# A change to a kernel

A Trainium2 kernel in raw Bass. Each change is traced through the code before it is run; then its result is given, and at the end why.

## The inputs

The reference program's inputs, by name, type and shape:

~~~text
L0_attn_hidden_states: float32 [4, 2048, 256]
L0_attn_in_proj_w: float32 [1024, 256]
L0_attn_conv_w: float32 [512, 4]
L0_attn_conv_b: float32 [512]
L0_attn_x_proj_w: float32 [96, 512]
L0_attn_dt_proj_w: float32 [512, 64]
L0_attn_dt_proj_b: float32 [512]
L0_attn_A_log: float32 [512, 16]
L0_attn_D_param: float32 [512]
L0_attn_out_proj_w: float32 [256, 512]
L0_ffn_wqkv: float32 [2, 256, 1536]
L0_ffn_q_scale: float32 [2, 64]
L0_ffn_k_scale: float32 [2, 64]
L0_ffn_wo: float32 [2, 512, 256]
L0_ffn_ln_g: float32 [2, 256]
L0_ffn_ln_b: float32 [2, 256]
L0_ffn_w1: float32 [2, 256, 1364]
L0_ffn_b1: float32 [2, 1364]
L0_ffn_w2: float32 [2, 682, 256]
L0_ffn_b2: float32 [2, 256]
L1_attn_Wq: float32 [256, 256]
L1_attn_bq: float32 [256]
L1_attn_Wk: float32 [256, 256]
L1_attn_bk: float32 [256]
L1_attn_Wv: float32 [256, 256]
L1_attn_bv: float32 [256]
L1_attn_gamma: float32 [256]
L1_attn_beta: float32 [256]
L1_ffn_gate_w: float32 [64, 256]
L1_ffn_gate_b: float32 [64]
L1_ffn_w1: float32 [64, 176, 256]
L1_ffn_w2: float32 [64, 256, 176]
L1_ffn_w3: float32 [64, 176, 256]
L1_ffn_ws1: float32 [352, 256]
L1_ffn_ws2: float32 [256, 352]
L1_ffn_ws3: float32 [352, 256]
~~~

## The kernel

This version passes the check below. Parts that the changes do not touch are left out, as marked.

~~~python
from contextlib import ExitStack
import numpy as np
import concourse.bass as bass
from concourse import mybir
from concourse.alu_op_type import AluOpType as ALU
F32 = mybir.dt.float32
BF16 = mybir.dt.bfloat16
I32 = mybir.dt.int32
ACT = mybir.ActivationFunctionType
AX = mybir.AxisListType
P = 128
B, L, D = 4, 2048, 256
T = B * L
NT = T // P
WPB = L // P
CH = 512
CT = CH // P
NC = T // CH
# ... lines 19 to 23 left out
HID = int(D * 4 * 2 / 3)
# ... lines 25 to 30 left out
SLOTS = 70
NS = 5
DI, NST, WC, R = 512, 16, 4, 64
Q = DI // P
CPB = L // CH
# ... lines 36 to 46 left out
BJ = -(-HID // NJ)
# ... lines 48 to 54 left out
def program(nc, A, out, book):
# ... lines 56 to 65 left out
    def rows(stage, slot, n, shift=0):
        at = (stage * SLOTS + slot) * P + shift
        return xs[at:at + n, :]
# ... lines 69 to 91 left out
    def sb(name, shape, dt=F32):
        return ctx.enter_context(nc.sbuf_tensor(name + tag, shape, dt))
    def ps(name, cols):
        return ctx.enter_context(nc.psum_tensor(name + tag, [P, cols], F32))
    def sem(name):
        return nc.alloc_semaphore(name + tag)
    return sb, ps, sem
def setup(nc, ctx, A, rows, tabs, ident, identb, mhalf, zrow):
    sb, ps, sem = allocators(nc, ctx)
# ... lines 101 to 104 left out
        sem(n) for n in ("id0", "zrow", "tab_load", "ltab", "zeros", "tabs"))
    s_id1 = sem("id1")
    with nc.Block() as block:
        @block.gpsimd
        def _(pool):
            pool.memset(zrow[:], 0.0).then_inc(s_zrow, 1)
            pool.memset(mhalf[:], -0.5)
            pool.memset(ident[:], 0.0)
            pool.memset(identb[:], 0.0).then_inc(s_id0, 1)
            pool.wait_ge(s_id0, 1)
            for m in (ident, identb):
                pool.affine_select(out=m[:], in_=m[:], compare_op=ALU.not_equal, fill=1.0, base=0,
                                   pattern=[[-1, P]], channel_multiplier=1).then_inc(s_id1, 1)
        @block.vector
        def _(dve):
            dve.wait_ge(s_load, 16 * (1 + 6 * NL))
            for l in range(NL):
                dve.tensor_tensor(out=ltab[:, l], in0=base[:], in1=fac[:, l:l + 1, :].to_broadcast([P, WPB, 4 * DK]),
                                  op=ALU.mult).then_inc(s_ltab, 1)
        @block.sync
        def _(sp):
            sp.dma_start(base[:], A["c_rotary"].rearrange("w p c -> p w c")).then_inc(s_load, 16)
            for l in range(NL):
                for q, nm in enumerate(("L0_ffn_q_scale", "L0_ffn_k_scale")):
                    s = A[nm][l:l + 1, :]
                    o = 2 * q * DK
                    for dst, src in ((o, s), (o + DK, s[:, HK:DK]), (o + DK + HK, s[:, 0:HK])):
                        n = src.shape[1]
                        sp.dma_start(fac[:, l, dst:dst + n], src.to_broadcast([P, n])).then_inc(s_load, 16)
            sp.wait_ge(s_zrow, 1)
            for s in range(NS - 1):
                for b in range(B):
                    sp.dma_start(rows(s, tile_slot(b * WPB), 1, -1), zrow[0:1, :]).then_inc(s_zeros, 16)
            for l in range(NL):
                sp.wait_ge(s_ltab, l + 1)
                sp.dma_start(tabs[l * L:(l + 1) * L, :].rearrange("(w p) c -> p w c", p=P),
                             ltab[:, l]).then_inc(s_tabs, 16)
            sp.wait_ge(s_zeros, 16 * (NS - 1) * B)
            sp.wait_ge(s_tabs, 16 * NL)
def mamba(nc, ctx, A, rows, x_in, ssm_out, ident, mhalf):
    sb, ps, sem = allocators(nc, ctx)
    NG, BANKS, STEPS = 4, 4, Q * 4
    TILES = STEPS * 4
    dl_d = nc.dram_tensor("delta_rows", [2, DI, CH], F32).ap()
    du_d = nc.dram_tensor("drive_rows", [2, DI, CH], F32).ap()
    bc_d = nc.dram_tensor("bc_rows", [2, 2 * NST, CH], F32).ap()
    w_in = sb("w_in", [P, DH, 2 * DI])
    w_xp = sb("w_xp", [P, Q, R + 2 * NST])
    w_dt = sb("w_dt", [R, DI])
    w_out = sb("w_out", [P, Q, D])
    cw = sb("cw", [P, Q, WC])
    cb, dtb, dpar = (sb(n, [P, Q]) for n in ("cb", "dtb", "dpar"))
    am = sb("am", [P, Q, 4, NG])
    skipw = sb("skipw", [P, Q, P])
    taps = sb("taps", [P, Q, WC, P])
    fold = sb("fold", [P, 32])
    one = sb("one", [P, 1])
    xin = sb("xin", [P, CT, D])
    nst, nmv, nrs, nnb = sb("nst", [P, CT, 6]), sb("nmv", [P, CT, 2]), sb("nrs", [P, CT]), sb("nnb", [P, CT])
    xT = sb("mxT", [P, DH, CH])
# ... lines 165 to 174 stand in the diff
    p_acc = ps("p_acc", CH)
    p_f = [ps(f"p_f{k}", CH) for k in range(3)]
    s_win, s_w, s_x, s_sxn, s_st, s_bw = (sem("m_" + n) for n in ("win", "weights", "x", "sxn", "st", "bw"))
    s_rep, s_bcr = ([sem(f"m_{n}{k}") for k in range(2)] for n in ("rep", "bcr"))
    s_dw = [sem(f"m_dw{q}") for q in range(Q)]
    s_one, s_aexp, s_aneg, s_skipw, s_fold, s_taps = (
        sem("m_" + n) for n in ("one", "aexp", "aneg", "skipw", "fold", "taps"))
    s_nst, s_nmv, s_nva, s_nrs, s_nnb, s_nrm = (sem("m_" + n) for n in ("nst", "nmv", "nva", "nrs", "nnb", "nrm"))
    s_tr, s_inx, s_inz, s_xp, s_dt, s_ac, s_op = (sem("m_" + n) for n in ("tr", "inx", "inz", "xp", "dt", "ac", "op"))
# ... lines 184 to 193 stand in the diff
            def turn(f):
                pe.wait_ge(s_nrm, f + 1)
                for h, k in ((0, 2), (1, 0)):
                    if f > 0:
                        pe.wait_ge(s_zr, 4 * (f - 1) + 2 + h)
                    for j in range(CT):
                        ins = pe.transpose(p_f[k][:, j * P:(j + 1) * P], xin[:, j, h * P:(h + 1) * P], ident[:])
                ins.then_inc(s_tr, 1)
            def project(k, o, done):
                for h in range(DH):
                    ins = pe.matmul(p_f[k][:], w_in[:, h, o:o + P], xT[:, h], start=(h == 0), stop=(h == DH - 1))
                ins.then_inc(done, 1)
            def in_x(f, q):
                if q == 0:
                    pe.wait_ge(s_xT, f + 1)
                    if f > 0:
                        pe.wait_ge(s_zr, 4 * f)
                elif q == 3:
                    pe.wait_ge(s_xr, 4 * f + 1)
                project((q + 1) % 3, q * P, s_inx)
            def convolve(f, q):
                if q < 3:
                    pe.wait_ge(s_xr, 4 * f + q + 2)
                else:
                    pe.wait_ge(s_u, 4 * f + 1)
                for i in range(WC):
                    ins = pe.matmul(p_f[(q + 2) % 3][:], taps[:, q, i], xr[:, q, i:i + CH], start=(i == 0),
                                    stop=(i == WC - 1))
                ins.then_inc(s_cv, 1)
# ... lines 223 to 229 stand in the diff
                    pe.wait_ge(s_xd, f + 1)
                elif q == 3:
                    pe.wait_ge(s_rl, 4 * f + 1)
                pe.matmul(p_f[(q + 1) % 3][:], w_dt[:, q * P:(q + 1) * P], xd[0:R, :], start=True,
                          stop=True).then_inc(s_dt, 1)
            def out_proj(e, j):
                half = j // 2
                if j == 0:
                    pe.wait_ge(s_yz, 4 * e + 4)
                if j % 2 == 0:
                    if e + 2 < NC:
                        pe.wait_ge(s_rl, 4 * (e + 2) + 2 + half)
                    elif e + 2 == NC:
                        pe.wait_ge(s_zr, 4 * (NC - 1) + 2 + half)
                    else:
                        pe.wait_ge(s_so, 2 * e)
                for q in range(Q):
                    ins = pe.matmul(p_f[2 - 2 * half][:, (j % 2) * D:(j % 2 + 1) * D],
                                    sz[e % 2][:, q, j * P:(j + 1) * P], w_out[:, q, :], start=(q == 0), stop=(q == Q - 1))
                ins.then_inc(s_op, 1)
            def in_z(f, q):
                if q == 0:
                    pe.wait_ge(s_rl, 4 * f + 4)
                elif q == 3:
                    pe.wait_ge(s_zr, 4 * f + 1)
                elif f > 1:
                    pe.wait_ge(s_so, 2 * (f - 2) + q)
                else:
                    pe.wait_ge(s_rl, 4 * f + 1 + q)
                project((q + 1) % 3, DI + q * P, s_inz)
            def front(c, n):
                if n in (8, 9, 10, 11) and c > 0:
                    out_proj(c - 1, n - 8)
                f = c + 2 if n > 13 else c + 1
                if f < 0 or f >= NC:
                    return
                if n == 0:
                    in_x(f, 2)
                    in_x(f, 3)
                elif n in (1, 2, 3, 4):
                    convolve(f, n - 1)
                elif n == 5:
                    x_proj(f)
                elif n in (6, 7):
                    dt_proj(f, 2 * n - 12)
                    dt_proj(f, 2 * n - 11)
                elif n in (11, 12):
                    in_z(f, n - 11)
                elif n == 13:
                    in_z(f, 2)
                    in_z(f, 3)
                elif n == 14:
                    turn(f)
                elif n == 15:
                    in_x(f, 0)
                    in_x(f, 1)
            def add_states(c, q, g):
                s = (c * Q + q) * NG + g
# ... lines 288 to 295 stand in the diff
                ins.then_inc(s_ac, 1)
            pe.wait_ge(s_win, 16)
            for c in (-2, -1):
                if c == -1:
                    pe.wait_ge(s_w, 16 * WLOADS)
                    pe.wait_ge(s_taps, 1)
                for n in range(STEPS):
                    front(c, n)
            pe.wait_ge(s_skipw, 1)
            pe.wait_ge(s_fold, 1)
            for c in range(NC):
                for n in range(STEPS):
                    front(c, n)
                    add_states(c, n // NG, n % NG)
            for j in range(4):
                out_proj(NC - 1, j)
        @block.scalar
        def _(act):
            def norm(f):
                act.wait_ge(s_nnb, f + 1)
                for j in range(CT):
                    ins = act.activation(xin[:, j], xin[:, j], ACT.Identity, bias=nnb[:, j:j + 1],
                                         scale=nrs[:, j:j + 1])
                ins.then_inc(s_nrm, 1)
            def turn(f):
                if f > 0:
                    act.wait_ge(s_inz, 4 * f)
                act.wait_ge(s_tr, f + 1)
                act.activation(xT[:, 0], p_f[2][:], ACT.Copy)
                act.activation(xT[:, 1], p_f[0][:], ACT.Copy).then_inc(s_xT, 1)
            def in_x(f, q):
                if q == 0:
                    act.wait_ge(s_carry, f + 1)
                act.wait_ge(s_inx, 4 * f + q + 1)
                act.activation(xr[:, q, WC - 1:], p_f[(q + 1) % 3][:], ACT.Copy).then_inc(s_xr, 1)
            def in_z(f, q):
                if q == 0 and f > 1:
                    act.wait_ge(s_op, 4 * (f - 1))
# ... lines 334 to 345 stand in the diff
                act.activation(sz[c % 2][:], sz[c % 2][:], ACT.Silu).then_inc(s_sz, 1)
                act.preload_act_table_set("natural_log_exp_and_others")
            def x_proj(f):
                if f > 0:
                    act.wait_ge(s_dt, 4 * f)
                    act.wait_ge(s_bw, 16 * f)
                act.wait_ge(s_xp, f + 1)
                act.activation(xd[:], p_f[0][0:96, :], ACT.Copy).then_inc(s_xd, 1)
            def dt_proj(f, q):
                if f > 0:
                    act.wait_ge(s_dw[q], 32 * f)
                act.wait_ge(s_dt, 4 * f + q + 1)
                act.activation(ee[:, q], p_f[(q + 1) % 3][:], ACT.Abs, bias=dtb[:, q:q + 1])
                act.activation(dl[:, q], p_f[(q + 1) % 3][:], ACT.Relu, bias=dtb[:, q:q + 1]).then_inc(s_rl, 1)
            def softplus(f, half):
                m, e = 2 * f + half + 1, ee[:, 2 * half:2 * half + 2]
                act.wait_ge(s_rl, 4 * f + 2 * half + 2)
                act.activation(e, e, ACT.Exp, scale=-1.0).then_inc(s_ea, 1)
                act.wait_ge(s_ea, m)
                act.activation(e, e, ACT.Ln, bias=one[:]).then_inc(s_ln, 1)
            def out_proj(e, half):
                if half == 0 and e > 0:
                    act.wait_ge(s_st, 16 * e)
                act.wait_ge(s_op, 4 * e + 2 * half + 2)
                act.activation(so[:, 2 * half:2 * half + 2].rearrange("p j d -> p (j d)"), p_f[2 - 2 * half][:],
                               ACT.Copy).then_inc(s_so, 1)
            def front(c, n):
                if n == 2 and c >= 0:
                    silu_z(c)
                if n in (10, 12) and c > 0:
                    out_proj(c - 1, (n - 10) // 2)
                if n == 13 and c + 2 < NC:
                    norm(c + 2)
                f = c + 2 if n > 14 else c + 1
                if f < 0 or f >= NC:
                    return
                if n in (0, 1):
                    in_x(f, 2 * n)
                    in_x(f, 2 * n + 1)
                elif n in (3, 5):
                    silu_u(f, (n - 3) // 2)
                elif n == 6:
                    x_proj(f)
                elif n == 7:
                    dt_proj(f, 0)
                    dt_proj(f, 1)
                elif n == 8:
                    softplus(f, 0)
                    dt_proj(f, 2)
                elif n == 9:
                    dt_proj(f, 3)
                elif n == 10:
                    softplus(f, 1)
                elif n in (12, 13):
                    in_z(f, n - 12)
                elif n == 14:
                    in_z(f, 2)
                    in_z(f, 3)
# ... lines 404 to 413 stand in the diff
                if g == 0:
                    act.wait_ge(s_rep[use % 2], 128 * (use // 2 + 1))
                for j in range(4):
                    i = (use * NG + g) * 4 + j
                    if i >= BANKS:
                        save_last(i - BANKS)
                    act.activation(p_h[:, (i % BANKS) * CH:(i % BANKS + 1) * CH], dlrep[use % 2][:, j], ACT.Exp,
                                   scale=am[:, q, j, g:g + 1]).then_inc(s_ex, 1)
            for n in range(STEPS):
                front(-2, n)
            act.wait_ge(s_w, 16 * WLOADS)
            act.wait_ge(s_one, 1)
            for n in range(STEPS):
                front(-1, n)
                if n == 6:
                    act.activation(am[:], am[:], ACT.Exp).then_inc(s_aexp, 1)
            act.wait_ge(s_aneg, 1)
            for c in range(NC):
                for n in range(STEPS):
                    decay(c, n // NG, n % NG)
                    front(c, n)
            out_proj(NC - 1, 0)
            out_proj(NC - 1, 1)
        @block.vector
        def _(dve):
            def stats(c):
                dve.wait_ge(s_x, 16 * (c + 1))
                for j in range(CT):
                    ins = dve.bn_stats(nst[:, j], xin[:, j])
                ins.then_inc(s_nst, 1)
                dve.wait_ge(s_nst, c + 1)
                for j in range(CT):
                    ins = dve.bn_aggr(nmv[:, j], nst[:, j])
                ins.then_inc(s_nmv, 1)
                dve.wait_ge(s_nmv, c + 1)
                dve.tensor_scalar(nnb[:], nmv[:, :, 0], -1.0, None, ALU.mult)
                dve.tensor_scalar(nrs[:], nmv[:, :, 1], 1e-5, None, ALU.add).then_inc(s_nva, 1)
            def scan(i):
# ... lines 452 to 470 stand in the diff
                                  in1=crep[c % 2][:, s % NG], op=ALU.mult).then_inc(s_hc, 1)
            def gate(c, q):
                dve.wait_ge(s_sz, c + 1)
                dve.wait_ge(s_ac, (c * Q + q + 1) * NG)
                dve.tensor_tensor(out=sz[c % 2][:, q], in0=p_acc[:], in1=sz[c % 2][:, q], op=ALU.mult).then_inc(s_yz, 1)
            dve.memset(one[:], 1.0).then_inc(s_one, 1)
            stats(0)
            dve.wait_ge(s_w, 16 * WLOADS)
            for q in range(Q):
                for i in range(WC):
                    ins = dve.tensor_scalar(taps[:, q, i], ident[:], cw[:, q, i:i + 1], None, ALU.mult)
            ins.then_inc(s_taps, 1)
            stats(1)
            dve.tensor_reduce(fold[:], ident[:].rearrange("p (a m) -> p m a", a=4), AX.X, ALU.add).then_inc(s_fold, 1)
            for q in range(Q):
                ins = dve.tensor_scalar(skipw[:, q], ident[:], dpar[:, q:q + 1], None, ALU.mult)
            ins.then_inc(s_skipw, 1)
            dve.wait_ge(s_aexp, 1)
            dve.tensor_scalar(am[:], am[:], -1.0, None, ALU.mult).then_inc(s_aneg, 1)
            scan(0)
            for c in range(NC):
                for n in range(STEPS):
                    for j in range(4):
# ... lines 494 to 500 stand in the diff
                    if n == 5 and c + 2 < NC:
                        stats(c + 2)
            gate(NC - 1, Q - 1)
        @block.gpsimd
        def _(pool):
            def rstd(c):
                pool.wait_ge(s_nva, c + 1)
                pool.tensor_tensor(out=nrs[:], in0=nrs[:], in1=mhalf[:, 0:CT], op=ALU.pow).then_inc(s_nrs, 1)
                pool.wait_ge(s_nrs, c + 1)
                pool.tensor_tensor(out=nnb[:], in0=nnb[:], in1=nrs[:], op=ALU.mult).then_inc(s_nnb, 1)
            def carry(f):
                if f > 0:
                    pool.wait_ge(s_cv, 4 * f)
                if f % CPB == 0:
                    pool.memset(xr[:, :, 0:WC - 1], 0.0).then_inc(s_carry, 1)
# ... lines 516 to 526 stand in the diff
                if g == 0:
                    pool.wait_ge(s_rep[use % 2], 128 * (use // 2 + 1))
                if g == 0 and q == 0:
                    pool.wait_ge(s_bcr[c % 2], 128 * (c // 2 + 1))
                if s > 1:
                    pool.wait_ge(s_sc, 4 * (s - 1))
                pool.tensor_tensor(out=db[s % 2][:], in0=durep[use % 2][:],
                                   in1=brep[c % 2][:, g:g + 1, :].to_broadcast([P, 4, CH]),
                                   op=ALU.mult).then_inc(s_db, 1)
            carry(0)
            rstd(0)
            rstd(1)
# ... lines 539 to 552 stand in the diff
                if c > 0:
                    sp.wait_ge(s_tr, c)
                    sp.wait_ge(s_sxn, 16 * c)
                sp.dma_start(xin[:], tiles(x_in[c * CH:(c + 1) * CH, :])).then_inc(s_x, 16)
            def store_xn(c):
                sp.wait_ge(s_nrm, c + 1)
                sp.dma_start(tiles(rows(0, chunk_slot(c), CH)), xin[:]).then_inc(s_sxn, 16)
            def store_out(e):
                sp.wait_ge(s_so, 2 * e + 2)
                sp.dma_start(tiles(ssm_out[(e + 1) * CH:(e + 2) * CH, :]), so[:]).then_inc(s_st, 16)
            def spread_bc(f):
                k = f % 2
                sp.wait_ge(s_xd, f + 1)
# ... lines 566 to 572 stand in the diff
                        sp.dma_start(dst[32 * a:32 * a + 32].rearrange("p g t -> p (g t)"),
                                     bc_d[k, o + 4 * a:o + 4 * a + 4, :].rearrange("g t -> (g t)").unsqueeze(0)
                                     .to_broadcast([32, NG * CH])).then_inc(s_bcr[k], 16)
            def store_delta(f, q):
                sp.wait_ge(s_sp, 4 * f + q + 1)
                sp.dma_start(dl_d[f % 2, q * P:(q + 1) * P, :], dl[:, q]).then_inc(s_dw[q], 16)
                sp.wait_ge(s_du, 4 * f + q + 1)
                sp.dma_start(du_d[f % 2, q * P:(q + 1) * P, :], du[:, q]).then_inc(s_dw[q], 16)
            def spread_delta(c, q):
                use = c * Q + q
                if use > 1:
                    sp.wait_ge(s_ex, 16 * (use - 1))
                    sp.wait_ge(s_db, NG * (use - 1))
                sp.wait_ge(s_dw[q], 32 * (c + 1))
                for dst, src in ((dlrep, dl_d), (durep, du_d)):
                    for a in range(4):
                        sp.dma_start(dst[use % 2][32 * a:32 * a + 32], src[c % 2, q * P:(q + 1) * P, :].rearrange(
                            "(j p) t -> p j t", p=32)).then_inc(s_rep[use % 2], 16)
            load_x(0)
            sp.dma_start(w_in[:], A["L0_attn_in_proj_w"].rearrange("(c p) n -> p c n", p=P)).then_inc(s_win, 16)
            sp.dma_start(cw[:], A["L0_attn_conv_w"].rearrange("(q p) n -> p q n", p=P)).then_inc(s_w, 16)
            for dst, nm in ((cb, "L0_attn_conv_b"), (dtb, "L0_attn_dt_proj_b"), (dpar, "L0_attn_D_param")):
                for q in range(Q):
                    sp.dma_start(dst[:, q:q + 1], A[nm].unsqueeze(1)[q * P:(q + 1) * P, :]).then_inc(s_w, 16)
            sp.dma_start(w_xp[:], A["L0_attn_x_proj_w"].rearrange("(q p) n -> p q n", p=P)).then_inc(s_w, 16)
            sp.dma_start(w_dt[:], A["L0_attn_dt_proj_w"]).then_inc(s_w, 16)
            for a in range(4):
                sp.dma_start(am[32 * a:32 * a + 32].rearrange("p q j g -> p (q j) g"),
                             A["L0_attn_A_log"][:, 4 * a:4 * a + 4].rearrange("(r p) g -> p r g", p=32)).then_inc(s_w, 16)
            sp.dma_start(w_out[:], A["L0_attn_out_proj_w"].rearrange("(q p) n -> p q n", p=P)).then_inc(s_w, 16)
            store_xn(0)
            load_x(1)
            spread_bc(0)
            store_xn(1)
            store_delta(0, 0)
            spread_delta(0, 0)
            for q in (1, 2, 3):
                store_delta(0, q)
            for c in range(NC):
                spread_delta(c, 1)
                if c + 2 < NC:
                    load_x(c + 2)
                spread_delta(c, 2)
                if c + 1 < NC:
# ... lines 617 to 623 stand in the diff
                if c + 1 < NC:
# ... lines 625 to 630 stand in the diff
WLOADS = 20
def attention(nc, ctx, A, rows, tabs, l, ident, identb, mhalf, xb_d):
    sb, ps, sem = allocators(nc, ctx, f"_{l}")
    wqkv = sb("wqkv", [P, DH, 3 * INNER])
    wo = sb("wo", [P, INNER // P, D])
    hx = [sb(f"hx{k}", [P, D]) for k in range(2)]
    tab = [sb(f"tab{k}", [P, 4, DK]) for k in range(2)]
    mskb, msk = sb("mskb", [P, 2, 2 * P], BF16), sb("msk", [P, 2, 2 * P])
    res = [sb(f"res{k}", [P, D]) for k in range(2)]
    xo = [sb(f"xo{k}", [P, D]) for k in range(2)]
    hT = sb("hT", [P, DH, P])
    sq = sb("sq", [P, 2 * INNER])
    n2 = [sb(f"n2{k}", [P, 2 * H]) for k in range(2)]
    rn = [sb(f"rn{k}", [P, 2 * H]) for k in range(2)]
    qsc = [sb(f"qsc{u}", [P, H]) for u in range(RING)]
    rc, rsn = sb("rot_cos", [P, 2 * INNER]), sb("rot_sin", [P, 2 * INNER])
    qkT = [sb(f"qkT{u}", [P, 2 * INNER]) for u in range(RING)]
    vv = [sb(f"v{u}", [P, INNER]) for u in range(RING)]
    prob, probT = [sb(f"prob{h}", [P, H // 2, 2 * P]) for h in "AB"], sb("probT", [P, H // 2, 2, P])
    nb = sb("nb", [P, H])
    den = [sb(f"den{k}", [P, H]) for k in range(2)]
    rden = sb("rden", [P, H])
    o_sb, oT = sb("o_sb", [P, INNER]), sb("oT", [P, INNER])
    p_qk, p_v, p_s, p_t, p_o = (ps(n, w) for n, w in (
        ("p_qk", 2 * INNER), ("p_v", INNER), ("p_s", 2 * INNER), ("p_t", 2 * INNER), ("p_o", INNER)))
    ZR = 4
    NZ = NE * CAP // (ZR * P)
    slot_zeros = sb("slot_zeros", [P, ZR * EXT]) if l == 0 else None
    s_w, s_none, s_zeros, s_zeroed = (sem(n) for n in ("a_weights", "a_none", "a_zeros", "a_zeroed"))
    s_hx, s_tab, s_res, s_out = ([sem(f"a_{n}{k}") for k in range(2)] for n in ("hx", "tab", "res", "out"))
    s_hT, s_qk, s_v, s_qkT, s_oT, s_wo = (sem("a_" + n) for n in ("hT", "qk", "v", "qkT", "oT", "wo"))
    s_s, s_nb, s_exp, s_pt, s_pe, s_pa, s_pv = (
        [sem(f"a_{n}{h}") for h in "AB"] for n in ("s", "nb", "exp", "pt", "pe", "pa", "pv"))
    s_mskb, s_msk = sem("a_mskb"), sem("a_msk")
    s_hTe, s_sq, s_ve, s_qkTe, s_oTe = (sem("a_" + n) for n in ("hT_ev", "sq", "v_ev", "qkT_ev", "oT_ev"))
    s_rs, s_n2, s_n2c, s_rden, s_o, s_xo = (sem("a_" + n) for n in ("rs", "n2", "n2c", "rden", "o", "xo"))
    s_rn, s_rot, s_qsc, s_kn = (sem("a_" + n) for n in ("rn", "rot", "qsc", "kn"))
    qk4 = p_qk[:].rearrange("p (a h c) -> p a h c", a=2, h=H)
    rc4 = rc[:].rearrange("p (a h c) -> p a h c", a=2, h=H)
    rs4 = rsn[:].rearrange("p (a h c) -> p a h c", a=2, h=H)
    pf = [x[:].rearrange("p j c -> p (j c)") for x in prob]
    tf = probT[:].rearrange("p j w c -> p (j w c)")
    def head_at(half, j):
        return 4 * half + 2 * (j % 2) + j // 2
    with nc.Block() as block:
        @block.tensor
        def _(pe):
            def turn_in(f):
                pe.wait_ge(s_hx[f % 2], 32 * (f // 2 + 1))
                if f > 0:
                    pe.wait_ge(s_ve, f)
                for c in range(DH):
                    ins = pe.transpose(p_v[:, c * P:(c + 1) * P], hx[f % 2][:, c * P:(c + 1) * P], ident[:])
                ins.then_inc(s_hT, 1)
            def queries_keys(f):
                if f > 0:
# ... lines 687 to 706 left out
            def scores(t, half):
# ... lines 708 to 716 left out
                for a in range(2):
                    for w, there in enumerate((qkT[(t - 1) % RING], here)):
                        for g in range(2):
                            c = (2 * half + a) * P
                            at = ((2 * g + a) * 2 + w) * P
                            ins = pe.matmul(p_s[:, at:at + P], here[g * DK:(g + 1) * DK, c:c + P],
                                            there[g * DK:(g + 1) * DK, INNER + c:INNER + c + P],
                                            start=True, stop=True, skip_group_check=True)
# ... lines 725 to 737 left out
            def weighted_values(t, half):
# ... lines 739 to 744 left out
                for j in range(4):
                    h = head_at(half, j)
                    for w, u in enumerate(((t - 1) % RING, t % RING)):
                        ins = pe.matmul(p_o[:, h * DK:(h + 1) * DK], probT[:, j, w, :], vv[u][:, h * DK:(h + 1) * DK],
                                        start=(w == 0), stop=(w == 1), skip_group_check=True)
# ... lines 750 to 788 left out
        def _(act):
            def turn_out(t):
# ... lines 791 to 793 left out
                act.activation(oT[:], p_o[:], ACT.Copy).then_inc(s_oTe, 1)
            def turn_in(f):
# ... lines 796 to 798 left out
                act.activation(hT[:].rearrange("p c t -> p (c t)"), p_v[:, 0:D], ACT.Copy).then_inc(s_hTe, 1)
            def exps(t, half):
# ... lines 801 to 803 left out
                for j in range(4):
                    h = head_at(half, j)
                    ins = act.activation(prob[half][:, j], prob[half][:, j], ACT.Exp, bias=nb[:, h:h + 1], scale=-1.0,
                                         accum_out=den[t % 2][:, h:h + 1])
                ins.then_inc(s_exp[half], 1)
            def turn_prob(t, half):
# ... lines 810 to 814 left out
                act.activation(tf[:, 0:INNER], p_t[:, 0:INNER], ACT.Copy).then_inc(s_pa[half], 1)
            def turn_qk(f):
# ... lines 817 to 819 left out
                act.activation(qkT[f % RING][:], p_qk[:], ACT.Copy).then_inc(s_qkTe, 1)
# ... lines 821 to 825 left out
            def values(f):
# ... lines 827 to 829 left out
                act.activation(vv[f % RING][:], p_v[:], ACT.Copy).then_inc(s_ve, 1)
# ... lines 831 to 953 left out
        def _(sp):
            def load_tile(f):
# ... lines 956 to 962 left out
                at = (l * WPB + f % WPB) * P
                sp.dma_start(tab[k][:].rearrange("p a c -> p (a c)"), tabs[at:at + P, :]).then_inc(s_tab[k], 16)
# ... lines 965 to 986 left out
def gated(nc, ctx, A, rows, l, ident, mhalf):
    sb, ps, sem = allocators(nc, ctx, f"_{l}")
# ... lines 989 to 1007 left out
    with nc.Block() as block:
        @block.sync
        def _(sp):
            def load_h(c):
                if c > 1:
                    sp.wait_ge(s_norm, c - 1)
                for src, cols in ((0, slice(0, P)), (-1, slice(P, D))):
                    sp.dma_start(h[c % 2][:, :, cols],
                                 tiles(rows(2 * l + 1, chunk_slot(c), CH, src)[:, cols])).then_inc(s_h[c % 2], 16)
            sp.dma_start(w1[:], A["L0_ffn_w1"][l].rearrange("(c p) n -> p c n", p=P)).then_inc(s_w, 16)
            b1f = A["L0_ffn_b1"][l].unsqueeze(1)
            for j in range(NJ):
                n = BLK[j]
                sp.dma_start(w2[0:n, j, :], A["L0_ffn_w2"][l, j * BJ:j * BJ + n, :]).then_inc(s_w, 16)
                for q in range(2):
                    at = q * HID + j * BJ
                    sp.dma_start(b1[0:n, q, j:j + 1], b1f[at:at + n, :]).then_inc(s_w, 16)
# ... lines 1025 to 1083 left out
        def _(act):
            act.wait_ge(s_w, 16 * GLOADS)
            for c in range(NC):
                for j in range(NJ):
# ... lines 1088 to 1091 left out
                    act.activation(gg[k][0:n, :], p_g[k][0:n, :], ACT.Gelu, bias=b1[0:n, 1, j:j + 1]).then_inc(s_gelu, 1)
# ... lines 1093 to 1162 left out
def route(nc, ctx, A, rows, x_in, ssm_out, xb_d, x1_d, xn1_d, y_d, kv_d, ident, mhalf, zrow):
    sb, ps, sem = allocators(nc, ctx)
# ... lines 1165 to 1200 left out
    p_h = [ps(f"rp_h{k}", CH) for k in range(2)]
    lg = p_l[:, 0:CT * NE].rearrange("p (j e) -> p j e", j=CT)
    s_w, s_x, s_cs, s_sx1, s_sz, s_kvo, s_y0 = (
        sem("r_" + n) for n in ("weights", "x", "cs", "sx1", "sz", "kvo", "y0"))
    s_sxn, s_disp = ([sem(f"r_{n}{k}") for k in range(2)] for n in ("sxn", "disp"))
    s_tr, s_kp, s_ksum, s_kvsum, s_lg, s_pos, s_sp, s_z = (
# ... lines 1207 to 1210 left out
    s_lsum, s_lrec, s_sc, s_sb, s_m8, s_m6, s_mr, s_mkf, s_mb, s_ms, s_ma = (
# ... lines 1212 to 1217 left out
    with nc.Block() as block:
        @block.sync
        def _(sp):
# ... lines 1221 to 1246 left out
            for c in range(NC):
                u = c % CPB
# ... lines 1249 to 1258 left out
                if u == CPB - 1:
                    b = c // CPB
# ... lines 1261 to 1269 left out
        def _(pe):
# ... lines 1271 to 1296 left out
            def shared(c, j):
# ... lines 1298 to 1300 left out
                for q in range(2):
                    for f in range(DH):
                        ins = pe.matmul(p_h[q][0:n, :], ws13[:, f, q, o:o + n], xT[:, f, :], start=(f == 0),
                                        stop=(f == DH - 1))
                ins.then_inc(s_sp, 1)
# ... lines 1306 to 1314 left out
            def key_sums(c):
                u = c % CPB
                if u == 0 and c > 0:
                    pe.wait_ge(s_kvst, c // CPB)
                pe.wait_ge(s_ka, c + 1)
                for j in range(CT):
                    ins = pe.matmul(p_ks, ones[:], kg[:, j], start=(u == 0 and j == 0), stop=False, skip_group_check=True)
# ... lines 1322 to 1324 left out
                for j in range(CT):
                    for f in range(DH):
                        fs = slice(f * P, (f + 1) * P)
                        ins = pe.matmul(p_kv[:, fs], kr[:, j, fs], vg[:, j, fs], start=False,
                                        stop=(u == CPB - 1 and j == CT - 1 and f == DH - 1), skip_group_check=True)
# ... lines 1330 to 1354 left out
        def _(act):
            def front(f):
                act.wait_ge(s_x, 48 * (f + 1))
                act.activation(f0[:], f0[:], ACT.Silu).then_inc(s_sf, 1)
            def turn(f):
                if f > 0:
                    act.wait_ge(s_lg, f)
                    act.wait_ge(s_kp, 4 * f)
                    act.wait_ge(s_sp, NJS * f)
                act.wait_ge(s_tr, f + 1)
                act.activation(xT[:].rearrange("p f t -> p (f t)"), p_tr[:], ACT.Copy).then_inc(s_xT, 1)
            def keys(c):
# ... lines 1367 to 1369 left out
                for j in range(CT):
                    act.wait_ge(s_kp, 4 * c + j + 1)
                    act.activation(kg[:, j], p_k[j % 2][:, 0:D], ACT.Gelu).then_inc(s_kg, 1)
                    act.activation(vg[:, j], p_k[j % 2][:, D:2 * D], ACT.Copy).then_inc(s_vg, 1)
            def gate_scores(c):
                if c > 0:
                    act.wait_ge(s_sc, c)
                act.wait_ge(s_lsub, c + 1)
                act.activation(lex[:], lsub[:], ACT.Exp).then_inc(s_lex, 1)
            def shared(c, j):
# ... lines 1380 to 1382 left out
                act.wait_ge(s_sp, NJS * c + j + 1)
                act.activation(sg[0:n, :], p_h[0][0:n, :], ACT.Silu).then_inc(s_sg, 1)
            def shared_out(c):
# ... lines 1386 to 1388 left out
                act.activation(zs[:].rearrange("p j d -> p (j d)"), p_tr[:], ACT.Copy).then_inc(s_zs, 1)
# ... lines 1390 to 1402 left out
        def _(dve):
# ... lines 1404 to 1441 left out
            def key_sums(c):
                b = c // CPB
# ... lines 1444 to 1455 left out
            def choose(c):
# ... lines 1457 to 1462 left out
                dve.tensor_tensor(out=xe[k][:, :, D:D + NE], in0=lex[:], in1=each(lrec), op=ALU.mult).then_inc(s_sc, 1)
                dve.wait_ge(s_sc, c + 1)
# ... lines 1465 to 1509 left out
            def shared(c, j):
# ... lines 1511 to 1514 left out
                dve.tensor_tensor(out=sh[0:n, j], in0=p_h[1][0:n, :], in1=sg[0:n, :], op=ALU.mult).then_inc(s_sh, 1)
# ... lines 1516 to 1523 left out
            for c in range(NC):
# ... lines 1525 to 1532 left out
                if c % CPB == CPB - 1:
# ... lines 1534 to 1572 left out
def experts(nc, ctx, A, xb_d, y_d, ident):
    sb, ps, sem = allocators(nc, ctx)
# ... lines 1575 to 1587 left out
    with nc.Block() as block:
# ... lines 1589 to 1632 left out
        def _(act):
            for m in range(0, NE, 2):
                for e in (m, m + 1):
# ... lines 1636 to 1638 left out
                    act.activation(xT[e % 2][:].rearrange("p f t -> p (f t)"), p_t[e % 2][:, 0:D],
                                   ACT.Copy).then_inc(s_xT, 1)
                for e in (m, m + 1):
# ... lines 1642 to 1644 left out
                    act.activation(sg[e % 2][:].rearrange("p b t -> p (b t)"), p_g[e % 2][0:EB, 0:2 * P],
                                   ACT.Silu).then_inc(s_sg, 1)
# ... lines 1647 to 1683 left out
def final(nc, ctx, A, x1_d, xn1_d, y_d, kv_d, out_rows, ident, mhalf):
    sb, ps, sem = allocators(nc, ctx)
    xn, x1, ym = ([sb(f"{n}{k}", [P, CT, D]) for k in range(CPB)] for n in ("fxn", "fx1", "fym"))
# ... lines 1687 to 1702 left out
    s_xn, s_x1, s_ym = ([sem(f"f_{n}{k}") for k in range(CPB)] for n in ("xn", "x1", "ym"))
# ... lines 1704 to 1709 left out
    with nc.Block() as block:
        @block.sync
        def _(sp):
            def loads(f):
                k, rowsf = f % CPB, slice(f * CH, (f + 1) * CH)
                if f >= CPB:
                    sp.wait_ge(s_fin, f - CPB + 1)
# ... lines 1717 to 1729 left out
            for c in range(NC):
                if c % CPB == 0:
                    b = c // CPB
# ... lines 1733 to 1743 left out
        def _(pe):
            def queries(f):
                if f > 0:
                    pe.wait_ge(s_xT, f)
                pe.wait_ge(s_xn[f % CPB], 16 * (f // CPB + 1))
                for h in range(DH):
                    for j in range(CT):
                        ins = pe.transpose(p_tr[:, h * CH + j * P:h * CH + (j + 1) * P],
                                           xn[f % CPB][:, j, h * P:(h + 1) * P], ident[:])
# ... lines 1753 to 1762 left out
            def attend(c):
# ... lines 1764 to 1771 left out
                if c % CPB == 0:
                    pe.wait_ge(s_kv, 16 * (c // CPB + 1))
# ... lines 1774 to 1776 left out
                for j in range(CT):
                    for f in range(DH):
                        at = j * D + f * P
                        ins = pe.matmul(p_o[:, at:at + P], qrT[:, f, j * P:(j + 1) * P], kv[:, f * P:(f + 1) * P],
# ... lines 1781 to 1790 left out
        def _(act):
            def queries(f):
# ... lines 1793 to 1795 left out
                act.activation(xT[:].rearrange("p f t -> p (f t)"), p_tr[:], ACT.Copy).then_inc(s_xT, 1)
# ... lines 1797 to 1800 left out
            def attend(c):
# ... lines 1802 to 1804 left out
                act.activation(qrT[:].rearrange("p f t -> p (f t)"), p_t2[:], ACT.Copy).then_inc(s_qrT, 1)
                act.wait_ge(s_ym[c % CPB], 16 * (c // CPB + 1))
                act.activation(ym[c % CPB][:], ym[c % CPB][:], ACT.Silu).then_inc(s_sy, 1)
# ... lines 1808 to 1813 left out
        def _(dve):
# ... lines 1815 to 1829 left out
            def attend(c):
                s1, u = s1_[c % 2], c % CPB
# ... lines 1832 to 1842 left out
                dve.wait_ge(s_xn[u], 16 * (c // CPB + 1))
# ... lines 1844 to 1878 left out
        def _(pool):
# ... lines 1880 to 1882 left out
            def attend(c):
                s1, u = s1_[c % 2], c % CPB
                if c % CPB == 0:
                    pool.wait_ge(s_kv, 16 * (c // CPB + 1))
# ... lines 1887 to 1893 left out
                pool.wait_ge(s_x1[u], 16 * (c // CPB + 1))
# ... lines 1895 to 1902 left out
    half = np.arange(0, DK, 2, dtype=np.float32)
# ... lines 1904 to 1943 left out
~~~

## The check

Each version is built for the chip and then run in the instruction-level simulator with its race detector on. The run must end, and the outputs must be finite and agree with the reference within bounds. A version can fail by a data race, a semaphore race, a deadlock, NaN or inf, wrong values, a read of memory that it has not written, or a refusal by the build. The simulator fills memory that was never written with NaN and refuses most reads of bytes that still belong to an earlier tile.

## Change 1, to the kernel above

~~~diff
--- before.py
+++ after.py
@@ -165,10 +165,12 @@
     xr = sb("xr", [P, Q, WC - 1 + CH])
     xd = sb("xd", [R + 2 * NST, CH])
     ee, dl, du = (sb(n, [P, Q, CH]) for n in ("ee", "dl", "du"))
-    uu, sz = ([sb(f"{n}{k}", [P, Q, CH]) for k in range(2)] for n in ("uu", "sz"))
+    uu = [sb(f"uu{k}", [P, CH]) for k in range(6)]
+    sz = [sb(f"sz{k}", [P, Q, CH]) for k in range(2)]
     brep, crep = ([sb(f"{n}{k}", [P, NG, CH]) for k in range(2)] for n in ("brep", "crep"))
     dlrep, durep = ([sb(f"{n}{k}", [P, 4, CH]) for k in range(2)] for n in ("dlrep", "durep"))
     db, hh = ([sb(f"{n}{k}", [P, 4, CH]) for k in range(m)] for n, m in (("db", 2), ("hh", 2)))
+    hs = [sb(f"hs{k}", [P, CH]) for k in range(2)]
     hlast = sb("hlast", [P, TILES])
     so = sb("so", [P, CT, D])
     p_h = ps("p_h", BANKS * CH)
@@ -184,10 +186,14 @@
     s_xT, s_xr, s_zr, s_u, s_sz, s_xd, s_rl, s_ea, s_ln, s_hl, s_ex, s_so = (
         sem("m_" + n) for n in ("xT", "xr", "zr", "u", "sz", "xd", "rl", "ea", "ln", "hl", "ex", "so"))
     s_carry, s_cv, s_sc, s_hc, s_yz = (sem("m_" + n) for n in ("carry", "cv", "sc", "hc", "yz"))
-    s_sp, s_du, s_db = (sem("m_" + n) for n in ("sp", "du", "db"))
+    s_sp, s_du, s_db, s_hp = (sem("m_" + n) for n in ("sp", "du", "db", "hp"))
     def kept(i):
         b, at = i // (CPB * TILES), i % (CPB * TILES)
         return b * (CPB - 1) * TILES + at + 1
+    def u_at(c, q):
+        return uu[(c * Q + q) % 6]
+    def weighed(i):
+        return 3 * (i // 4) + i % 4
     with nc.Block() as block:
         @block.tensor
         def _(pe):
@@ -223,7 +229,7 @@
             def x_proj(f):
                 pe.wait_ge(s_u, 4 * f + 4)
                 for q in range(Q):
-                    ins = pe.matmul(p_f[0][0:96, :], w_xp[:, q, :], uu[f % 2][:, q], start=(q == 0), stop=(q == Q - 1))
+                    ins = pe.matmul(p_f[0][0:96, :], w_xp[:, q, :], u_at(f, q)[:], start=(q == 0), stop=(q == Q - 1))
                 ins.then_inc(s_xp, 1)
             def dt_proj(f, q):
                 if q == 0:
@@ -288,8 +294,9 @@
                 if g == 0:
                     if s > 0:
                         pe.wait_ge(s_yz, c * Q + q)
-                    pe.matmul(p_acc[:], skipw[:, q], uu[c % 2][:, q], start=True, stop=False, skip_group_check=True)
-                pe.wait_ge(s_hc, 4 * s + 4)
+                    pe.matmul(p_acc[:], skipw[:, q], u_at(c, q)[:], start=True, stop=False, skip_group_check=True)
+                pe.wait_ge(s_hc, 3 * s + 3)
+                pe.wait_ge(s_hp, s + 1)
                 for j in range(4):
                     ins = pe.matmul(p_acc[32 * j:32 * j + 32, :], fold[:], hh[s % 2][:, j], start=False,
                                     stop=(g == NG - 1), skip_group_check=True)
@@ -334,12 +341,13 @@
                 act.wait_ge(s_inz, 4 * f + q + 1)
                 act.activation(sz[f % 2][:, q], p_f[(q + 1) % 3][:], ACT.Copy).then_inc(s_zr, 1)
             def silu_u(f, half):
-                if half == 0 and f > 1:
-                    act.wait_ge(s_ac, ((f - 2) * Q + 3) * NG + 1)
-                    act.wait_ge(s_du, 4 * (f - 1))
                 for q in (2 * half, 2 * half + 1):
+                    old = f * Q + q - 6
+                    if old >= 0:
+                        act.wait_ge(s_ac, old * NG + 1)
+                        act.wait_ge(s_du, old + 1)
                     act.wait_ge(s_cv, 4 * f + q + 1)
-                    act.activation(uu[f % 2][:, q], p_f[(q + 2) % 3][:], ACT.Silu, bias=cb[:, q:q + 1]).then_inc(s_u, 1)
+                    act.activation(u_at(f, q)[:], p_f[(q + 2) % 3][:], ACT.Silu, bias=cb[:, q:q + 1]).then_inc(s_u, 1)
                 act.preload_act_table_set("natural_log_exp_and_others")
             def silu_z(c):
                 act.wait_ge(s_zr, 4 * c + 4)
@@ -404,10 +412,14 @@
                 elif n == 15:
                     turn(f)
             def save_last(i):
-                act.wait_ge(s_hc, i + 1)
+                if i % 4 == 0:
+                    act.wait_ge(s_sc, i + 1)
+                    src = hs[i // 4 % 2][:, CH - 1:CH]
+                else:
+                    act.wait_ge(s_hc, weighed(i))
+                    src = p_h[:, (i % BANKS + 1) * CH - 1:(i % BANKS + 1) * CH]
                 if i // TILES % CPB != CPB - 1:
-                    at = (i % BANKS + 1) * CH - 1
-                    act.activation(hlast[:, i % TILES:i % TILES + 1], p_h[:, at:at + 1], ACT.Copy).then_inc(s_hl, 1)
+                    act.activation(hlast[:, i % TILES:i % TILES + 1], src, ACT.Copy).then_inc(s_hl, 1)
                     act.wait_ge(s_hl, kept(i))
             def decay(c, q, g):
                 use = c * Q + q
@@ -452,19 +464,23 @@
                 c, s, j = i // TILES, i // 4, i % 4
                 first = c % CPB == 0
                 bank = p_h[:, (i % BANKS) * CH:(i % BANKS + 1) * CH]
+                state = hs[s % 2][:] if j == 0 else bank
                 if j == 0:
                     dve.wait_ge(s_db, s + 1)
+                    if s > 1:
+                        dve.wait_ge(s_hp, s - 1)
+                        dve.wait_ge(s_hl, kept(i - 8))
                 if not first:
                     dve.wait_ge(s_hl, kept(i - TILES))
                 dve.wait_ge(s_ex, i + 1)
-                dve.tensor_tensor_scan(out=bank, data0=bank, data1=db[s % 2][:, j],
+                dve.tensor_tensor_scan(out=state, data0=bank, data1=db[s % 2][:, j],
                                        initial=0.0 if first else hlast[:, i % TILES:i % TILES + 1], op0=ALU.mult,
                                        op1=ALU.add).then_inc(s_sc, 1)
             def weigh(i):
                 c, s, j = i // TILES, i // 4, i % 4
-                if s % STEPS == 0 and j == 0:
+                if s % STEPS == 0 and j == 1:
                     dve.wait_ge(s_bcr[c % 2], 128 * (c // 2 + 1))
-                if j == 0 and s > 1:
+                if j == 1 and s > 1:
                     dve.wait_ge(s_ac, s - 1)
                 dve.wait_ge(s_sc, i + 1)
                 dve.tensor_tensor(out=hh[s % 2][:, j], in0=p_h[:, (i % BANKS) * CH:(i % BANKS + 1) * CH],
@@ -494,7 +510,8 @@
                         i = (c * STEPS + n) * 4 + j
                         if i + 1 < NC * TILES:
                             scan(i + 1)
-                        weigh(i)
+                        if j > 0:
+                            weigh(i)
                         use = c * Q + n // NG
                         if n % NG == 0 and j == 1 and use > 0:
                             gate((use - 1) // Q, (use - 1) % Q)
@@ -516,11 +533,20 @@
                 else:
                     pool.tensor_copy(xr[:, :, 0:WC - 1], xr[:, :, CH:CH + WC - 1]).then_inc(s_carry, 1)
             def delta(f, q):
-                m = 4 * f + q
                 pool.wait_ge(s_ln, 2 * f + q // 2 + 1)
                 pool.tensor_tensor(out=dl[:, q], in0=dl[:, q], in1=ee[:, q], op=ALU.add).then_inc(s_sp, 1)
-                pool.wait_ge(s_sp, m + 1)
-                pool.tensor_tensor(out=du[:, q], in0=dl[:, q], in1=uu[f % 2][:, q], op=ALU.mult).then_inc(s_du, 1)
+            def weighted(f, q):
+                pool.wait_ge(s_sp, 4 * f + q + 1)
+                pool.tensor_tensor(out=du[:, q], in0=dl[:, q], in1=u_at(f, q)[:], op=ALU.mult).then_inc(s_du, 1)
+            def weigh(s):
+                c = s // STEPS
+                if s % STEPS == 0:
+                    pool.wait_ge(s_bcr[c % 2], 128 * (c // 2 + 1))
+                if s > 1:
+                    pool.wait_ge(s_ac, s - 1)
+                pool.wait_ge(s_sc, 4 * s + 1)
+                pool.tensor_tensor(out=hh[s % 2][:, 0], in0=hs[s % 2][:], in1=crep[c % 2][:, s % NG],
+                                   op=ALU.mult).then_inc(s_hp, 1)
             def drive(c, q, g):
                 use = c * Q + q
                 s = use * NG + g
@@ -539,14 +565,23 @@
             carry(1)
             for q in range(Q):
                 delta(0, q)
+                weighted(0, q)
             for c in range(NC):
                 for n in range(STEPS):
                     drive(c, n // NG, n % NG)
+                    if c + n > 0:
+                        weigh(c * STEPS + n - 1)
+                    if n == 6 and c + 2 < NC:
+                        carry(c + 2)
                     if n == 8 and c + 2 < NC:
                         rstd(c + 2)
-                        carry(c + 2)
-                    if n in (9, 10, 11, 12) and c + 1 < NC:
-                        delta(c + 1, n - 9)
+                    if n in (9, 11, 13, 15) and c + 1 < NC:
+                        delta(c + 1, n // 2 - 4)
+                    if n in (10, 12, 14) and c + 1 < NC:
+                        weighted(c + 1, n // 2 - 5)
+                    if n == 0 and c > 0:
+                        weighted(c, 3)
+            weigh(NC * STEPS - 1)
         @block.sync
         def _(sp):
             def load_x(c):
@@ -566,7 +601,8 @@
                 sp.dma_start(bc_d[k], xd[R:96, :]).then_inc(s_bw, 16)
                 if f > 1:
                     sp.wait_ge(s_db, STEPS * (f - 1))
-                    sp.wait_ge(s_hc, TILES * (f - 1))
+                    sp.wait_ge(s_hc, 3 * STEPS * (f - 1))
+                    sp.wait_ge(s_hp, STEPS * (f - 1))
                 sp.wait_ge(s_bw, 16 * (f + 1))
                 for a in range(4):
                     for o, dst in ((0, brep[k]), (NST, crep[k])):
@@ -617,7 +653,7 @@
                     spread_bc(c + 1)
                 spread_delta(c, 3)
                 if c + 1 < NC:
-                    for q in range(Q):
+                    for q in range(3):
                         store_delta(c + 1, q)
                 if c > 0:
                     store_out(c - 1)
@@ -625,6 +661,8 @@
                     spread_delta(c + 1, 0)
                 if c + 2 < NC:
                     store_xn(c + 2)
+                if c + 1 < NC:
+                    store_delta(c + 1, 3)
             store_out(NC - 1)
             sp.wait_ge(s_sxn, 16 * NC)
             sp.wait_ge(s_st, 16 * NC)
~~~

### Trace

1. Hunks in order.
 - Buffers: `uu` becomes six [P, CH] tiles (was two [P, Q, CH]); `sz` is split off; `hs` (two [P, CH]) is new.
 - Semaphores and helpers: `hp` added; `u_at` and `weighed` added; `kept` appears only as context.
 - PE: `x_proj` and `add_states` read `u_at`; `add_states` waits on `s_hc` 3s+3 and `s_hp` s+1.
 - ACT: `silu_u` waits per block through `old`; `save_last` splits by i%4.
 - DVE: `scan` writes `hs` for j==0 and has two new waits; `weigh` runs only for j>0.
 - Pool: `delta` is split into `delta` and `weighted`; a new `weigh(s)`; carry/rstd/delta are rescheduled.
 - SP: `spread_bc` waits on `s_hc` and `s_hp`; `store_delta(c+1,3)` moves after `store_xn`.

2. Space and operands. `uu` shrinks from 16 KiB to 12 KiB per partition and `hs` adds 4 KiB, so growth is zero. Pool `weigh` reads `hs` and `crep` and writes `hh`, all SBUF; the Trainium skill's PSUM page forbids GpSimd any PSUM operand, and moving j=0 to `hs` respects that. Legal.

3. Counts for `s_hc`. DVE now increments three times per step. `weighed(i)` gives, for i=5, 3*1+1=4; increments before it are j=1,2,3 of step 0 and then j=1 of step 1, the fourth. PE at s=0 asks 3 and `s_hp` 1; at s=255 asks 768 and 256. `spread_bc` f=2 asks 48 and 16, chunk 0 complete. All consistent.

4. Bank 0 reuse. Does `Exp` for tile i+4 overwrite bank 0 too early? For i%4==0 `save_last` does `act.wait_ge(s_sc, i + 1)`; the scan is now the last reader of that bank, and its increment closes the question. For j>0, `s_hc` from the later weigh covers both reads.

5. `uu` ring. For f=1, q=2: old=0, and `s_ac` >= 1 and `s_du` >= 1; the skip matmul of block 0 precedes the first accumulate increment. For f=c+1, q=3: old=4c+1, requiring `s_ac` 16c+5, given by `add_states` at PE n=4, while ACT asks at n=5 and PE's `x_proj` asks for `s_u` at n=5. Does that lock? `add_states` at n=4 needs the DVE weigh of step 4, behind `scan` of step 5 tile 0, behind `decay(c,5)`, which ACT issues before `front(c,5)`. It closes. `s_du` 4c+2 comes from `weighted(c,1)` on Pool at (c-1, n=12), earlier.

6. Pool order. At n, `drive(n)` waits `s_sc` >= 4(s-1), then `weigh(s-1)` waits `s_sc` >= 4(s-1)+1. `scan` of tile 4s waits `s_db` s+1, already issued ahead, and `s_hp` s-1, from `weigh(s-2)`, issued before `drive(s)`. No cycle. `carry(c+2)` at n=6 asks `s_cv` 4(c+2), produced by PE at n=1..4 of the same c. `weighted(c,3)` at n=0 of chunk c precedes SP's `spread_delta(c,1)`, needed only at n=4; SP's `spread_delta(c,0)` is ahead of `store_delta(c,3)`, so Pool's `drive(c,0)` is not held.

7. The new reuse guard on `hs`: `dve.wait_ge(s_hl, kept(i - 8))` under `if s > 1`, for every j==0 tile. Can this value always be reached? `s_hl` is incremented only in `save_last`, under `if i // TILES % CPB != CPB - 1`. With L=2048, CH=512, CPB=4 and TILES=64, tiles 192..255 of each batch are not saved; a batch gives 192 increments.

 First trip: i=8, `kept(0)`: b=0, at=0, value 1; ACT's `save_last(0)` ran before the `Exp` of tile 4. Good. Middle: i=132, `kept(124)` = 125; tile 124 is in chunk 1, saved as the 125th. Good. i=196: `kept(188)` = 189, tile 188 in chunk 2. Good.

 Then i=200, s=50, chunk 3: `kept(192)`: b = 192//256 = 0, at = 192, value 0*3*64 + 192 + 1 = 193. `save_last(192)`: 192//64%4 = 3, so no increment. The count stands at 192 after tile 191.

8. Where could the 193rd increment come from? The next saved tile is 256 (256//64%4 = 0). `save_last(256)` is called in `decay` for tile 260, first waits `s_sc` >= 257, and `s_sc` reaches 257 only after DVE's `scan(256)`. DVE issues scans in order and sits at the wait before `scan(200)`, with `s_sc` = 200. So DVE waits for ACT's 193rd save, and ACT would need 57 more scans from DVE. A closed cycle.

 Is the old use of `kept` affected? `if not first: kept(i - TILES)` gives at <= 191 always, and the use inside `save_last` is under the same condition as the increment; only the new call leaves the valid range.

9. How the rest stops. ACT goes on to the `Exp` calls whose `save_last` still holds: `save_last(200)` waits `s_sc` >= 201 and stops. PE waits on `s_hc` for step 50. Pool's `drive` needs `s_sc` from step 50 and waits too. No other printed instruction increments `s_hl`.

10. Does anything fail earlier? `hs[s%2]` rewritten at step s is guarded by `s_hp` s-1 (the Pool reader) and `s_hl` (the ACT reader) for chunks 0 to 2. `hh[s%2][:, 0]` is guarded by Pool's `s_ac` s-1, and `crep` by `s_bcr` plus the two waits in `spread_bc`. `hlast` is overwritten after `s_sc` or `s_hc` proves its scan done. No race turns up before tile 200.

11. Weighing. The ring of `uu`, the split of `weigh` and the counts hold. The wait at tile 200 of chunk 3 is independent of timing: it demands a 193rd save that lies behind itself. The forecast is a hang in the mamba stage, certain on every schedule.

Verdict before the run: it deadlocks (chance of passing: 2 in 100).

### Result

The version deadlocked.

~~~text
DeadlockException: Deadlock detected!
simulate(): machine quiescent with 14 timeline(s) still parked — deadlock:
  Core 0: DVE waits for ACT, ACT waits for DVE.
  Core 0: DVE is stuck at I-9233 (EventSemaphore, just before kernel.py:476): m_hl (Sem142) is 192 and must be >= 193. ACT I-4453 (Activation, kernel.py:422) would add 1, but comes 112 instructions after I-4258, where ACT is stuck; 575 more instructions would add to it.
  Core 0: ACT is stuck at I-4258 (Activation, kernel.py:432): m_hc (Sem148) is 149 and must be >= 150.
~~~

## Trying a fix

Steps 7 and 8 already found it. DVE's `m_hl` 192 against 193 is `kept(192)`, asked before `scan(200)`. ACT's `m_hc` 149 against 150 is `weighed(199)`, whose weigh follows that scan. The guard must cover only tiles that `save_last` copies; the other `kept` calls stay in range.

~~~diff
--- before.py
+++ after.py
@@ -470,5 +470,6 @@
                     if s > 1:
                         dve.wait_ge(s_hp, s - 1)
-                        dve.wait_ge(s_hl, kept(i - 8))
+                        if (i - 8) // TILES % CPB != CPB - 1:
+                            dve.wait_ge(s_hl, kept(i - 8))
                 if not first:
                     dve.wait_ge(s_hl, kept(i - TILES))
~~~

From tile 200 to 260 the wait disappears. The old `hs` contents there have no ACT reader, and `s_hp` still covers Pool's read. At tile 264 `kept(256)` again asks 193, which ACT supplies before the `Exp` of tile 260. Counts and space are otherwise unchanged. The remaining risk is a second fault that the hang hid at the batch change, in the last chunk or in numerical values; the recounted ring and Pool order make that unlikely. Chance of passing: 90 in 100.

The patched version passed the check.

The pass confirms that dropping the wait for unsaved tiles lets the mamba stage finish with correct values; the patched version was not run on a chip. It cures the fault: the wait remains wherever ACT copies from `hs`, so no order is added and no overlap or part of the change is given up. The forecast's "tile 200 to 260" covers the first batch; the guard skips the same stretch in later batches, in the last one only up to tile 1020, where the tiles end. The printed code shows no other place to mend.

## Why change 1 failed

A wait may count only increments that can come while it still holds its queue, so none that lies behind the wait itself; the rule comes from the queue order in the code. Before the change, `kept` was called in two places, and both kept to it: in `save_last` under the same condition as the increment, and in `scan` under `if not first`, where `i - TILES` always names a saved tile.

A chip would hang too (not run): the Trainium skill's hang page names unsatisfiable semaphore waits as a cause.

The trace in hindsight. The trace's forecast was right, and steps 7 and 8 decided it.

Step 1 is wrong that `rstd` is rescheduled: it stays at `n == 8`, and only `carry` and the split `delta` move.

Step 9 is false in three places:
- "`save_last(200)` waits `s_sc` >= 201 and stops": ACT stops earlier, in `save_last(199)`.
- "PE waits on `s_hc` for step 50": `add_states` of step 49 already asks 3*49+3, one more than had come.
- "Pool's `drive` needs `s_sc` from step 50": `drive` of step 51 asks 200, which was reached; by the code Pool stops in `weigh(50)`, which asks 201.

The counts of steps 3, 5 and 6 agree with the code. The patched version leaves these lines unchanged, so its pass settles in the simulator the doubts closed there and in step 10.

To carry over. When a change adds a wait on a semaphore whose increment is conditional, as `s_hl` is here, evaluate the waited value for a tile that the condition skips, and check that the next increment does not lie behind the wait itself.
